# A change to a kernel

A Trainium2 kernel in raw Bass. Each change is traced through the code before it is run; then its result is given, and at the end why.

## The inputs

From the reference program:

~~~python
kernel_name = 'mk_gnn_ffn_d2_gnn_r16_f707b8'
~~~

The reference program's inputs, by name, type and shape:

~~~text
x: float32 [3125, 256]
src: int32 [100000]
dst: int32 [100000]
edge_attr_64: float32 [100000, 64]
L0_gnn_W1: float32 [320, 512]
L0_gnn_b1: float32 [512]
L0_gnn_W2: float32 [512, 256]
L0_gnn_b2: float32 [256]
L0_ffn_gate_w: float32 [256, 16]
L0_ffn_gate_b: float32 [16]
L0_ffn_w1: float32 [16, 256, 512]
L0_ffn_w2: float32 [16, 256, 512]
L0_ffn_w3: float32 [16, 512, 256]
L1_gnn_W: float32 [256, 256]
L1_gnn_b: float32 [256]
L1_ffn_attention_mask: float32 [8, 1, 1, 256]
L1_ffn_wr: float32 [256, 1]
L1_ffn_br: float32 [1]
L1_ffn_w1: float32 [256, 1024]
L1_ffn_b1: float32 [1024]
L1_ffn_w2: float32 [1024, 256]
L1_ffn_b2: float32 [256]
~~~

## The kernel

This version passes the check below. Parts that the changes do not touch are left out, as marked.

~~~python
from contextlib import ExitStack
import concourse.bass as bass
from concourse import mybir
ALU = mybir.AluOpType
ACT = mybir.ActivationFunctionType
AX = mybir.AxisListType
F32 = mybir.dt.float32
BF16 = mybir.dt.bfloat16
F16 = mybir.dt.float16
I32 = mybir.dt.int32
U32 = mybir.dt.uint32
N = 3125
NT = 25
D = 256
# ... lines 15 to 20 left out
SLP = 1920
# ... lines 22 to 24 left out
KR = 126
# ... lines 26 to 32 left out
NX = 16
HID = 512
NS = 64
# ... lines 36 to 43 left out
RG = 4
NAB = 8
AB0 = 2
NEV = 4
OHR = 8
# ... lines 49 to 54 stand in the diff
GROUPS = [list(range(a, min(a + 4, NT))) for a in range(0, NT, 4)]
COMB = [list(range(a, min(a + 2, NT))) for a in range(0, NT, 2)]
# ... lines 57 to 59 left out
NGR = len(GROUPS)
PASSES = [list(range(0, 10)), list(range(10, 19)), list(range(19, 25))]
PAIRS = [[p[i:i + 2] for i in range(0, len(p), 2)] for p in PASSES]
ALL_PAIRS = [pr for p in PAIRS for pr in p]
# ... lines 64 to 71 stand in the diff
        self.arena, self.at = arena, at
    def __call__(self, shape, dt=F32):
# ... lines 74 to 77 left out
        assert self.at + words <= HB, (self.at, words)
        v = self.arena[:, self.at:self.at + words]
        self.at += words
# ... lines 81 to 89 left out
class Lane:
    def __init__(self, e):
        self.e, self.got, self.n, self.at = e, {}, {}, None
    def wait_ge(self, sem, val):
        if val > self.got.get(sem.name, 0):
            self.e.wait_ge(sem, val)
            self.got[sem.name] = val
    def done(self, ins, sem):
        ins.then_inc(sem, 1)
        self.n[sem.name] = self.n.get(sem.name, 0) + 1
        self.at = (sem, self.n[sem.name])
        return self.at
    def hold(self):
        if self.at:
            self.wait_ge(*self.at)
def bc(ap, axis, n):
    v = ap.unsqueeze(axis)
    shape = list(v.shape)
    shape[axis] = n
    return v.broadcast_to(shape)
# ... lines 110 to 123 left out
def program(nc, x, src, dst, attr, gW1, gb1, gW2, gb2, gate_w, gate_b, ew1, ew2, ew3,
            cW, cb, amask, wr, br, fw1, fb1, fw2, fb2, out):
    ctx = ExitStack()
    with ctx:
        def sb(name, shape, dt=F32):
            return ctx.enter_context(nc.sbuf_tensor(name, shape, dt))
# ... lines 130 to 133 left out
        PS = [ctx.enter_context(nc.psum_tensor(f"ps{i}", [128, 512], F32)) for i in range(8)]
        X = sb("X", [128, NT, D])
        XB = sb("XB", [128, NT, D])
        ident = sb("ident", [128, 128])
        iof = sb("iof", [128, 128])
        iop = sb("iop", [128, 1])
        tri = sb("tri", [128, 128])
        ones = sb("ones", [128, 128])
        padc = sb("padc", [128, 1])
# ... lines 143 to 151 left out
        b2g = sb("b2g", [128, D])
        gw = sb("gw", [128, 2, NX])
        gb = sb("gb", [128, NX])
        cWT = sb("cWT", [128, 2, D])
        cbr = sb("cbr", [128, D])
        wrr = sb("wrr", [128, D])
        brr = sb("brr", [128, 1])
        fb1c = sb("fb1c", [128, 8])
        fb2r = sb("fb2r", [128, D])
# ... lines 161 to 167 left out
        top = sb("top", [128, NT, 2])
        tok_in = sb("tok_in", [128, NS], U32)
        epsc = sb("epsc", [128, 1])
        neg1 = sb("neg1", [1, PADS], I32)
        io16 = sb("io16", [128, NX])
        io25 = sb("io25", [128, NT])
        iob25 = sb("iob25", [128, NT], BF16)
# ... lines 175 to 180 stand in the diff
        gf = sb("gf", [128, 1], I32)
        gst = sb("gst", [128, 1])
        cf = sb("cf", [128, 7], I32)
# ... lines 184 to 188 left out
        cidx = sb("cidx", [128, NSB], U32)
# ... lines 190 to 192 left out
        yidx = sb("yidx", [128, KT], U32)
        tab = sb("tab", [128, 8, 15], I32)
# ... lines 195 to 198 left out
        ei = sb("ei", [128, NS], I32)
        newx = sb("newx", [128, NS], I32)
        tok_out = sb("tok_out", [128, NS], U32)
        arena = sb("arena", [128, HB])
        xt_d = nc.dram_tensor("xt_scr", [NT * 128, D], F32).ap()
        y2_d = nc.dram_tensor("y2_scr", [NT * 256, D], F32).ap()
        a_d = nc.dram_tensor("a_scr", [SL * 75 * 128], F16).ap()
        xh_d = nc.dram_tensor("xh_scr", [NT * 128, D], F32).ap()
# ... lines 207 to 211 left out
        ca = Cut(arena)
        azf = ca([512])
# ... lines 214 to 217 left out
        ca = Cut(arena, early + NQ * 65)
# ... lines 219 to 233 left out
        Di = Cut(arena, ca.at)([GE], I32)
        Df = Cut(arena, ca.at + GE)([GE])
# ... lines 236 to 242 left out
        TOP = HB - 3 * SLP
        io16j = Cut(arena, TOP - SLP // 2)([SLP], F16)
        assert ca.at <= TOP - SLP // 2
        ca = Cut(arena, TOP)
        Hg = ca([NSB, 128], I32)
        Dg = ca([NSB, 128], I32)
        Sg = ca([NSB, 128], I32)
        carry = Cut(arena, TOP - SLP // 2)([2, 65])
        cmpc = Cut(arena, TOP)([2, SLP], F16)
        prod = Cut(arena, TOP + SLP)([SLP])
        ub = Cut(arena, TOP + 2 * SLP)([SLP])
        Cf = Dg.bitcast(F32)
        Bf = Sg.bitcast(F32)
        ca = Cut(arena, 10240)
        cWn = ca([2, D])
        weights_at = ca.at
        assert early + NQ * 65 <= weights_at
# ... lines 260 to 291 stand in the diff
        yb = ca([4, D])
        ca2 = Cut(arena, ca.at)
        W3 = Cut(arena, 3072)([NW, 4, D])
        ca = Cut(arena)
        xsb = ca([4, D])
        xT = ca([2, D])
        hs = ca([HID])
        hid = ca([2, HID])
        assert ca.at <= 3072
# ... lines 301 to 307 stand in the diff
        ev3 = ew3.rearrange("e (k p) n -> p (e k) n", p=128)
        ohc = ca2([4 * OHR, 75, 2], BF16)
        ohb = ca2([4 * OHR, 128, 2], BF16)
        ohb_end = ca2.at
# ... lines 312 to 314 left out
        ca = Cut(arena)
# ... lines 316 to 318 left out
        assert HB - NAB * 640 + AB0 * 640 >= ohb_end
        gr = Cut(arena, ca.at)([RG * 2, 512])
        CT2 = ca([2, 2, 256])
        cz = ca([2, D])
        jk = ca([D])
        wsum = ca([NT])
        wm = ca([NT])
        ca = Cut(arena)
        XT3 = ca([2, 2, 512])
        HT3 = ca([8, 512])
        xg = ca([NR, D])
        ohr = ca([8, 128, 4], BF16)
        x3g = ca([NR, D])
        yz = ca([2, D])
# ... lines 333 to 357 left out
        st_dp, st_dc, st_zero, ld_D, ld_DS = (sem(n) for n in ("st_dp", "st_dc", "st_zero", "ld_D", "ld_DS"))
# ... lines 359 to 365 left out
        st_ys = sems("st_ys", 4)
        ld_g = sems("ld_g", RG)
# ... lines 368 to 370 left out
        g_iota = sem("g_iota")
# ... lines 372 to 385 left out
        def sync_program(eng):
# ... lines 387 to 395 left out
            e.wait_ge(g_iota, 1)
# ... lines 397 to 408 left out
            for d_, s_ in ((dc_d, dst), (sc_d, src)):
# ... lines 410 to 412 left out
                e.wait_ge(g_iota, 3)
                eng.dma_start(row(d_[NE:CH * 128]), padt[:, 0:CH * 128 - NE]).then_inc(st_dc, 16)
            e.wait_ge(v_goff, 1)
            for k in range(NQ):
                e.wait_ge(p_seg, k - RA + 1)
# ... lines 418 to 424 stand in the diff
                a, b = g[0], g[-1] + 1
                e.wait_ge(a_xh1, b)
                eng.dma_start(xt_d[a * 128:b * 128, :].rearrange("(t p) d -> p t d", p=128), XB[:, a:b, :]).then_inc(st_xt, 16)
            def expert_weights(i):
                s, m = i % NW, lane_slot(i)
                e.wait_ge(v_once, V_EI)
                e.wait_ge(v_once, V_SLOT)
                e.wait_ge(p_h2, i - NW + 1)
                fresh = eng.value_load(newx[0:1, m:m + 1], min_val=0, max_val=1)
                with eng.If(fresh):
                    r = eng.value_load(ei[0:1, m:m + 1], min_val=0, max_val=NX - 1)
                    eng.dma_start(W1[:, s, :, :], ev1[:, bass.ds(r * 2, 2), :]).then_inc(ld_e1[s], 16)
                    r = eng.value_load(ei[0:1, m:m + 1], min_val=0, max_val=NX - 1)
# ... lines 438 to 444 left out
                with eng.If(fresh):
                    r = eng.value_load(ei[0:1, m:m + 1], min_val=0, max_val=NX - 1)
# ... lines 447 to 473 left out
            for i in range(NS + 1):
                while i < NS and 2 * (m + 1) <= before_slot(i, 0):
                    adjacency_out(m)
                    m += 1
                if i and i - 1 + NW < NS:
                    expert_weights(i - 1 + NW)
                if i == NS - 2:
# ... lines 481 to 484 left out
                m += 1
            def pairs_in(g):
# ... lines 487 to 499 stand in the diff
                    e.wait_ge(st_y[g % NSY], 16 * (g // NSY))
                e.wait_ge(v_yl, b)
                eng.dma_start(y_d[a * 128:b * 128, :].rearrange("(t p) d -> p t d", p=128), yhl[:, a:b, :]).then_inc(st_y[g % NSY], 16)
            for g in range(RG):
                pairs_in(g)
            for g in range(len(COMB)):
                y_out(g)
                if g + RG < len(COMB):
                    pairs_in(g + RG)
# ... lines 509 to 518 left out
        def pool_program(eng):
            e = Lane(eng)
            def iota(ap, pattern, sem_, base=0, cm=0):
                eng.iota(ap, pattern=pattern, base=base, channel_multiplier=cm,
                         allow_small_or_imprecise_dtypes=True).then_inc(sem_, 1)
            eng.memset(neg1[:, :], -1).then_inc(g_iota, 1)
            eng.memset(azf, 0.0).then_inc(g_iota, 1)
            eng.memset(padt[:, :], PADNODE).then_inc(g_iota, 1)
            iota(iof[:, :], [[1, 128]], g_iota)
            iota(iop[:, :], [[0, 1]], g_iota, cm=1)
            iota(ioq, [[1, NQ]], g_iota)
            iota(ioh, [[1, NT]], g_iota)
            iota(ioc[:, :], [[128, 7]], g_iota, cm=1)
            iota(ioj[:, :], [[128, NSB]], g_iota, cm=1)
            iota(io16j, [[1, SLP]], g_iota)
            iota(m42[:, :], [[-3, 42]], g_iota, cm=1)
            iota(io16[:, :], [[1, NX]], g_iota)
            iota(io25[:, :], [[128, NT]], g_iota)
# ... lines 537 to 543 stand in the diff
            e.wait_ge(st_dp, 48)
            eng.indirect_dma_start(Di[0:NQ, :], None, dp_d.rearrange("(g c) -> g c", c=GE),
                                   bass.IndirectOffsetOnAxis(ap=gpi[0:NQ, 0:1], axis=0)).then_inc(ld_D, 16)
            e.wait_ge(v_once, V_IDX)
# ... lines 548 to 553 left out
            def tokens(i):
                m = lane_slot(i)
                e.wait_ge(v_once, V_IDS)
                e.wait_ge(st_xt, 16 * NGR)
                e.wait_ge(p_xT, i - 3)
                eng.indirect_dma_start(xsb[:, i % 4, :], None, xt_d,
                                       bass.IndirectOffsetOnAxis(ap=tok_in[:, m:m + 1], axis=0)).then_inc(ld_xs[i % 4], 16)
            for i in range(4):
                tokens(i)
            for i in range(NS):
                if i + 4 < NS:
                    tokens(i + 4)
                m = lane_slot(i)
# ... lines 567 to 573 stand in the diff
                e.wait_ge(p_k, k - NYV + 1)
                for i in range(NEV):
# ... lines 576 to 578 left out
            def results(g):
# ... lines 580 to 582 left out
                eng.dma_start(x3_d[a * 128:b * 128, :].rearrange("(t p) d -> p t d", p=128), X[:, a:b, :]).then_inc(st_x3, 16)
                f = min(b, NT - 1)
                if a < f:
                    eng.dma_start(out[a * 128:f * 128, :].rearrange("(t p) d -> p t d", p=128), X[:, a:f, :]).then_inc(st_out, 16)
                if b == NT:
                    eng.dma_start(out[(NT - 1) * 128:N, :], X[0:N - (NT - 1) * 128, NT - 1, :]).then_inc(st_out, 16)
            for pr in ALL_PAIRS:
                results(pr)
            def pull(r, into, frm, sem_):
                e.wait_ge(v_once, V_GID)
# ... lines 593 to 601 left out
            for r in range(NR):
                e.wait_ge(v_y, r + 1)
                e.wait_ge(v_once, V_SID)
                e.wait_ge(st_out, 16 * (NP_ + 1))
                eng.indirect_dma_start(
                    out, bass.IndirectOffsetOnAxis(ap=sid[:, r:r + 1], axis=0), x3g[:, r, :], None,
                    bounds_check=N - 1, oob_is_err=False).then_inc(st_fin, 16)
        def scalar_program(eng):
            e = Lane(eng)
            e.wait_ge(ld_cf, 128)
            eng.dma_start(X[:, 0:NT - 1, :], x[0:(NT - 1) * 128, :].rearrange("(t p) d -> p t d", p=128)).then_inc(ld_x, 16)
            e.wait_ge(v_pad, 4)
            eng.dma_start(X[0:N - (NT - 1) * 128, NT - 1, :], x[(NT - 1) * 128:N, :]).then_inc(ld_x, 16)
# ... lines 615 to 618 left out
            eng.dma_start(b2g[:, :], row(gb2).broadcast_to([128, D])).then_inc(ld_w0, 16)
            eng.dma_start(gw[:, :, :], gate_w.rearrange("(k p) n -> p k n", p=128)).then_inc(ld_w0, 16)
            eng.dma_start(gb[:, :], row(gate_b).broadcast_to([128, NX])).then_inc(ld_w0, 16)
            eng.dma_start(cbr[:, :], row(cb).broadcast_to([128, D])).then_inc(ld_w1, 16)
            eng.dma_start(wrr[:, :], wr.rearrange("d o -> o d").broadcast_to([128, D])).then_inc(ld_w1, 16)
            eng.dma_start(brr[:, :], br.rearrange("(a n) -> a n", a=1).broadcast_to([128, 1])).then_inc(ld_w1, 16)
            eng.dma_start(fb1c[:, :], fb1.rearrange("(c p) -> p c", p=128), allow_slow_non_contiguous=True).then_inc(ld_w1, 16)
            eng.dma_start(fb2r[:, :], row(fb2).broadcast_to([128, D])).then_inc(ld_w1, 16)
# ... lines 627 to 632 left out
            e.wait_ge(v_once, V_IDX)
            for m in range(NQ):
# ... lines 635 to 644 left out
                if 44 <= m < 44 + NT:
                    t = m - 44
                    e.wait_ge(v_once, V_NM0)
                    e.wait_ge(a_sum, t + 1)
                    eng.activation(XB[:, t, :], X[:, t, :], ACT.Square, bias=nm[:, t:t + 1],
                                   accum_out=mv[:, t, 1:2]).then_inc(a_sq, 1)
                if m == 44 + NT:
                    e.wait_ge(a_sq, NT)
                    eng.activation(rs[:, :], mv[:, :, 1], ACT.Sqrt, bias=epsc[:, 0:1], scale=1.0 / D).then_inc(a_rs0, 1)
                if 84 <= m < 84 + NT:
                    e.wait_ge(v_once, V_SHIFT0)
# ... lines 656 to 658 left out
            def turned(gi):
                if gi < NGR:
                    n = 128 * len(GROUPS[gi])
# ... lines 662 to 665 left out
            def gate_in(gi, c):
                if 0 <= gi < NGR:
                    n = 128 * len(GROUPS[gi])
                    e.wait_ge(p_gt, 2 * gi + c + 1)
# ... lines 670 to 679 stand in the diff
                    n = 128 * len(GROUPS[gi])
                    for c in range(4):
                        e.wait_ge(p_hid, 4 * gi + c + 1)
                        if gi > 1:
                            e.wait_ge(p_out, GROUPS[gi - 2][-1] + 1)
# ... lines 685 to 688 left out
                if 0 < gi <= NGR:
                    g = GROUPS[gi - 1]
# ... lines 691 to 696 left out
                    for t in g:
                        normalize(t, a_xh1)
# ... lines 699 to 707 stand in the diff
            eng.dma_start(f2, fw2.rearrange("(k p) n -> p k n", p=128)).then_inc(ld_f, 16)
            for h in range(2):
# ... lines 710 to 720 left out
            def adjacency(first, end):
                for h in range(2 * first, 2 * end):
# ... lines 723 to 731 left out
            for i in range(NS):
# ... lines 733 to 739 left out
            e.wait_ge(v_once, V_DEG)
            eng.activation(dinv[:, :], dinv[:, :], ACT.Sqrt).then_inc(a_deg, 1)
            for gi, g in enumerate(COMB):
# ... lines 743 to 745 left out
                e.wait_ge(st_xt, 16 * NGR)
                e.wait_ge(v_nm2, gi + 1)
                for t in g:
                    normalize(t, a_xn)
                    e.wait_ge(a_xn, t + 1)
                    e.wait_ge(p_y, NS)
                    e.wait_ge(p_h2, NS)
# ... lines 753 to 787 left out
        def vector_program(eng):
            e = Lane(eng)
            def own(ins):
                e.done(ins, v_own)
            def stats(t, sem_):
                e.hold()
                own(eng.bn_stats(st6[:, t, :], X[:, t, :]))
                e.hold()
                e.done(eng.bn_aggr(mv[:, t, :], st6[:, t, :]), sem_)
            def shift(a, b, sem_):
                e.hold()
                own(eng.reciprocal(rs[:, a:b], rs[:, a:b]))
# ... lines 800 to 803 left out
            e.done(eng.memset(srci[:, EL:EC], PADNODE), v_pad)
            e.done(eng.memset(X[:, NT - 1, :], 0.0), v_pad)
# ... lines 806 to 814 stand in the diff
            own(eng.memset(gf[0:1, :], 0))
            e.hold()
            own(eng.tensor_scalar(gf[:, :], gf[:, :], 7, None, ALU.logical_shift_right))
            e.hold()
            own(eng.tensor_tensor(gst[:, :], gf[:, :], iop[:, :], ALU.add))
            e.hold()
            e.done(eng.tensor_scalar(cmpg[0:NG, :], ioq[0:NG, :], gst[0:NG, 0:1], None, ALU.is_ge), v_cmp)
# ... lines 822 to 825 left out
            e.done(eng.scalar_tensor_tensor(hp128[0:NQ, :], iop[0:NQ, :], 1.0, gq[0:NQ, :], ALU.mult, ALU.subtract), v_once)
            own(eng.tensor_scalar(tmp, PS[7][:, 0:NQ], -1.0, None, ALU.add))
            e.hold()
            e.done(eng.tensor_scalar(goff, tmp, 128.0, float(LASTROW), ALU.mult, ALU.min), v_goff)
            own(eng.tensor_tensor(hq, ioq, tmp, ALU.subtract))
            e.hold()
            own(eng.tensor_scalar(hp128[0:NQ, :], hp128[0:NQ, :], 128.0, None, ALU.mult))
            own(eng.tensor_tensor(keep[:, 1:NQ], hq[:, 1:NQ], hq[:, 0:NQ - 1], ALU.is_equal))
# ... lines 834 to 908 left out
            for k in range(0, NQ, 2):
# ... lines 910 to 917 left out
                e.done(eng.tensor_tensor(lo[:, s:s + 2, :, 0:64], r1f[:, s:s + 2, :, :], r1b[:, s:s + 2, :, :, 1],
                                         ALU.subtract), v_lo)
                if k == 40:
                    e.wait_ge(a_sum, NT)
                    e.hold()
                    e.done(eng.tensor_scalar(nm[:, :], mv[:, :, 0], -1.0, None, ALU.mult), v_once)
                if k == 80:
                    e.wait_ge(a_rs0, 1)
                    e.hold()
                    own(eng.reciprocal(rs[:, :], rs[:, :]))
                    e.hold()
                    e.done(eng.tensor_tensor(nm[:, :], nm[:, :], rs[:, :], ALU.mult), v_once)
# ... lines 930 to 934 left out
            for g in GROUPS:
# ... lines 936 to 939 left out
                own(eng.tensor_scalar(cn[:, a:b], agg[:, a:b, 64], 1.0, None, ALU.max))
                e.hold()
# ... lines 942 to 965 stand in the diff
                    e.wait_ge(ld_w0, 16 * 7)
                    for t in g:
                        e.wait_ge(a_xh0, t + 1)
                        own(eng.tensor_tensor(X[:, t, :], X[:, t, :], b2g[:, :], ALU.add))
                    for t in g:
                        e.wait_ge(p_out, t + 1)
                        e.hold()
                        e.done(eng.tensor_tensor(X[:, t, :], X[:, t, :], PS[2 + 3 * (t % 2)][:, 0:256], ALU.add), v_x1)
# ... lines 974 to 976 left out
                if 0 <= gi - 2 < NGR:
                    g = GROUPS[gi - 2]
# ... lines 979 to 986 stand in the diff
                    e.hold()
                    own(eng.scalar_tensor_tensor(Cf, Dg, 25.0, Hg, ALU.mult, ALU.add))
# ... lines 989 to 1029 stand in the diff
            e.hold()
            own(eng.tensor_scalar(ei[:, :], io64f[:, :], float(NX - 1), None, ALU.min))
            e.hold()
            own(eng.tensor_tensor(newx[:, 1:NS], ei[:, 1:NS], ei[:, 0:NS - 1], ALU.not_equal))
            e.hold()
# ... lines 1035 to 1078 stand in the diff
                o = 4 * (g % OHR)
                cols = [c[:, 8 * g:8 * g + 8].rearrange("p (g r) -> p g r", r=2) for c in (CB, BB)]
                own(eng.tensor_tensor(ohc[:, o:o + 4, :, :], bc(iob2[:, 0:75, :], 1, 4), bc(cols[0], 2, 75), ALU.is_equal))
                e.done(eng.tensor_tensor(ohb[:, o:o + 4, :, :], bc(iob2[:, :, :], 1, 4), bc(cols[1], 2, 128), ALU.is_equal),
# ... lines 1083 to 1088 left out
            def count_step(c):
                if c < NCS:
                    e.wait_ge(p_deg, c - 3)
                    o = 4 * (c % 4)
                    own(eng.tensor_tensor(ohh[:, o:o + 4, :, :], bc(iob2[:, 0:NT, :], 1, 4),
                                          bc(shi[:, 8 * c:8 * c + 8].rearrange("p (g r) -> p g r", r=2), 2, NT), ALU.is_equal))
                    e.done(eng.tensor_tensor(ohl[:, o:o + 4, :, :], bc(iob2[:, :, :], 1, 4),
# ... lines 1096 to 1101 stand in the diff
                if i < NS:
                    make_until(before_slot(i + 1, 0))
# ... lines 1104 to 1108 left out
                if i:
                    e.wait_ge(p_y, i)
                    if i > 4:
                        e.wait_ge(st_ys[(i - 1) % 4], 16 * ((i - 1) // 4))
                    e.done(eng.tensor_copy(yb[:, (i - 1) % 4, :], PS[6][:, 0:256]), v_yb)
                if i < NS:
# ... lines 1115 to 1117 left out
                if 2 * i == NCS + 2:
# ... lines 1119 to 1121 left out
                    e.done(eng.tensor_tensor(dinv[:, NT - 1:NT], dinv[:, NT - 1:NT], padc[:, :], ALU.add), v_once)
            e.wait_ge(a_deg, 1)
            e.done(eng.reciprocal(dinv[:, :], dinv[:, :]), v_once)
            for gi in range(len(COMB) + 1):
# ... lines 1126 to 1132 stand in the diff
                        for t in g:
                            e.done(eng.scalar_tensor_tensor(X[:, t, :], gr[:, 2 * (gi % RG) + t - a, 256 * j:256 * j + 256],
                                                            top[:, t, j:j + 1], X[:, t, :], ALU.mult, ALU.add), v_c2)
                    e.hold()
                    for t in g:
                        own(eng.bn_stats(st6[:, t, :], X[:, t, :]))
# ... lines 1139 to 1141 left out
                if gi:
                    for t in COMB[gi - 1]:
                        e.wait_ge(a_yh, t + 1)
                        e.done(eng.scalar_tensor_tensor(yhl[:, t, 256:512], XB[:, t, :], YS, yhl[:, t, 0:256],
                                                        ALU.mult, ALU.subtract), v_yl)
                if gi < len(COMB):
                    e.wait_ge(a_rs2, gi + 1)
                    own(eng.reciprocal(rs[:, a:b], rs[:, a:b]))
# ... lines 1150 to 1153 left out
            def conv_pair(q):
# ... lines 1155 to 1165 left out
                for t in pr:
# ... lines 1167 to 1170 left out
                    e.done(eng.tensor_tensor(X[:, t, :], X[:, t, :], XB[:, t, :], ALU.add), v_res)
            q = 0
            for n in range(len(PASSES)):
# ... lines 1174 to 1179 left out
                for i, t in enumerate(PASSES[n]):
# ... lines 1181 to 1191 left out
            own(eng.tensor_scalar(jk[:, 0:1], padc[:, :], -1.0, 1.0, ALU.mult, ALU.add))
            own(eng.tensor_scalar(jk[:, 1:2], padc[:, :], -3.0e38, None, ALU.mult))
            def pads_last(ap):
# ... lines 1195 to 1201 stand in the diff
            e.done(eng.tensor_scalar(vv, wm, 0.0, 0.0, ALU.is_ge, ALU.add, accum_out=cnt3[:, 0:1]), v_cnt3)
            e.wait_ge(p_tot, 1)
            own(eng.tensor_scalar(one[:, 2:3], PS[5][:, 0:1], float(KEEP), None, ALU.is_lt))
            e.hold()
            own(eng.tensor_scalar(one[:, 0:1], one[:, 2:3], -2.0, 1.0, ALU.mult, ALU.add))
            own(eng.tensor_scalar(one[:, 1:2], one[:, 2:3], float(N - 2 * KEEP + 1), float(KEEP), ALU.mult, ALU.add))
# ... lines 1208 to 1212 left out
            for r, sh in enumerate(SHIFTS):
# ... lines 1214 to 1217 left out
                own(eng.tensor_tensor(cmp3[:, 0:n, :], bc(vv, 1, n), bc(cand.bitcast(F32)[:, 0:n], 2, NT), ALU.is_ge))
                e.hold()
                e.done(eng.tensor_reduce(cnt3[:, 0:n], cmp3[:, 0:n, :], AX.X, ALU.add), v_cnt3)
                e.wait_ge(p_tot, r + 2)
                own(eng.tensor_scalar(hit[:, 0:n], PS[5][:, 0:n], one[:, 1:2], 0.0, ALU.is_ge, ALU.add,
# ... lines 1223 to 1291 left out
        def tensor_program(eng):
            e = Lane(eng)
            e.wait_ge(v_cmp, 1)
            e.wait_ge(v_once, V_CST)
            eng.matmul(PS[6][0:NQ, 0:1], cmpg[0:NG, :], ones[0:NG, 0:1], start=True, stop=True)
            eng.matmul(PS[7][:, 0:NQ], ones[0:NG, :], cmpg[0:NG, :], start=True, stop=True).then_inc(p_once, 1)
# ... lines 1298 to 1303 left out
            e.wait_ge(v_once, V_DF)
# ... lines 1305 to 1314 left out
            e.wait_ge(v_once, V_IDX)
# ... lines 1316 to 1342 left out
            def gate_in(gi, c):
                if 0 <= gi < NGR:
                    e.wait_ge(a_xh1, GROUPS[gi][-1] + 1)
# ... lines 1346 to 1349 left out
            for gi in range(NGR + 2):
                if gi < NGR:
                    n, s = 128 * len(GROUPS[gi]), gi % 2
                    for c in range(4):
                        z = PS[3 + c % 2]
                        e.wait_ge(a_ht, 4 * gi + c - 1)
                        e.wait_ge(a_xt, GROUPS[gi][-1] + 1)
# ... lines 1357 to 1364 left out
                if 0 < gi <= NGR:
                    g, s = GROUPS[gi - 1], (gi - 1) % 2
                    for j, t in enumerate(g):
# ... lines 1368 to 1377 left out
                if gi > NGR:
                    gate_in(gi - 2, 0)
                    gate_in(gi - 2, 1)
                if 0 <= gi - 2 < NGR:
                    g = GROUPS[gi - 2]
                    e.wait_ge(v_lg, gi - 2)
                    for j, t in enumerate(g):
                        for c in range(2):
                            e.wait_ge(a_xt1, 2 * (gi - 2) + c + 1)
                            ins = eng.matmul(PS[6][:, NX * j:NX * j + NX], XT1[:, c, j * 128:(j + 1) * 128], gw[:, c, :],
# ... lines 1388 to 1396 stand in the diff
            e.wait_ge(v_x1, NT)
            for h in range(2):
# ... lines 1399 to 1404 left out
            e.wait_ge(a_ct, NGR)
            for a in range(2):
                for b in range(2):
# ... lines 1408 to 1419 stand in the diff
                e.wait_ge(a_xT, i)
                e.wait_ge(a_cols, 8)
                eng.transpose(PS[4][:, 0:128], xsb[:, i % 4, 0:128], ident[:, :])
                eng.transpose(PS[4][:, 128:256], xsb[:, i % 4, 128:256], ident[:, :]).then_inc(p_xT, 1)
            def adjacency(first, end):
                for g in range(first, end):
                    e.wait_ge(a_cw, 1)
                    e.wait_ge(v_onehot, g + 1)
                    for x_ in range(2):
                        h = 2 * g + x_
                        e.wait_ge(a_adj, h - 2)
                        for r in range(4 * x_, 4 * x_ + 4):
# ... lines 1432 to 1504 left out
            e.wait_ge(v_yb, NS)
            for n, tiles in enumerate(PASSES):
                for k in range(KT):
# ... lines 1508 to 1510 left out
                    for i, t in enumerate(tiles):
# ... lines 1512 to 1518 left out
                        lhs = ab[0:KR, (o + AB0) % NAB, i * 128:(i + 1) * 128]
# ... lines 1520 to 1530 left out
            def total(r):
# ... lines 1532 to 1534 left out
                eng.matmul(PS[5][:, 0:n], ones[:, :], cnt3[:, 0:n], start=True, stop=True).then_inc(p_tot, 1)
            for r in range(9):
                total(r)
            e.wait_ge(v_once, V_TWO)
            eng.matmul(PS[5][:, 0:2 * NT], tri[:, :], two, start=True, stop=True)
            eng.matmul(PS[6][:, 0:2 * NT], ones[:, :], two, start=True, stop=True).then_inc(p_once, 1)
            e.wait_ge(v_once, V_RID)
# ... lines 1542 to 1556 left out
            for gi, g in enumerate(GROUPS3):
# ... lines 1558 to 1567 left out
                for j, r in enumerate(g):
                    z = PS[(5, 6, 2, 7)[r % 4]][:, 0:256]
                    e.wait_ge(v_y, r - 3)
                    e.wait_ge(v_once, V_SID)
# ... lines 1572 to 1601 left out
~~~

## The check

Each version is built for the chip and then run in the instruction-level simulator with its race detector on. The run must end, and the outputs must be finite and agree with the reference within bounds. A version can fail by a data race, a semaphore race, a deadlock, NaN or inf, wrong values, a read of memory that it has not written, or a refusal by the build. The simulator fills memory that was never written with NaN and refuses most reads of bytes that still belong to an earlier tile.

## Change 1, to the kernel above

~~~diff
--- before.py
+++ after.py
@@ -49,6 +49,7 @@
 ABANK = (5, 7, 1)
 XT_AT = 86
 NCS = EC // 8
+OHS = ((0, 9), (9, 18), (18, NT))
 G0 = 4
 HB = 28600
 SHIFTS = (27, 23, 19, 15, 11, 7, 3, 0)
@@ -64,8 +65,8 @@
 NP_ = len(ALL_PAIRS)
 TBANK = [7] * 10 + [7, 0, 1]
 OBANK = [3] * 5 + [6] * 5 + [6, 2, 7]
-(V_CST, V_STA, V_DF, V_IDX, V_NM0, V_SHIFT0, V_COLS, V_M, V_EI, V_SLOT, V_IDS, V_DEG, V_DINV, V_TWO, V_RID, V_GID,
- V_SID) = range(1, 18)
+(V_CST, V_STA, V_DF, V_IDX, V_NM0, V_SHIFT0, V_COLS, V_M, V_SLOT, V_SLOT1, V_SLOT2, V_EI, V_IDS, V_DEG, V_DINV, V_TWO, V_RID,
+ V_GID, V_SID) = range(1, 20)
 P_STA, P_UB, P_POS, P_CW, P_IDS, P_TWO, P_RID = range(1, 8)
 class Cut:
     def __init__(self, arena, at=0):
@@ -175,6 +176,11 @@
         iob4 = sb("iob4", [128, 128, 4], BF16)
         iob2 = sb("iob2", [128, 128, 2], BF16)
         io64 = sb("io64", [128, NS])
+        iop1 = sb("iop1", [128, 1])
+        iotk = sb("iotk", [128, NT, 2], BF16)
+        notfirst = sb("notfirst", [128, NX, NT], BF16)
+        upto = sb("upto", [128, 128], BF16)
+        onesb = sb("onesb", [128, 128], BF16)
         io64f = sb("io64f", [128, NS])
         ones16 = sb("ones16", [128, 128], F16)
         padt = sb("padt", [1, 128], I32)
@@ -260,32 +266,28 @@
         CT = ca([2, 512])
         XT1 = ca([2, 512])
         lg = ca([NT, NX])
-        ex = ca([NT, NX])
+        ex = ca([NT, 2])
         mx = ca([NT, 8])
         mi = ca([NT, 8], U32)
-        sm = ca([NT])
         HT = ca([2, 4, 512])
         mlp_end = ca.at
         ca = Cut(arena, mlp_end)
         sm2 = ca([NT])
-        idf = ca([NT, 2])
-        M = ca([NT * 2, NX])
-        pos = ca([NT * 2, NX])
-        tot = ca([NT * 2, NX])
-        inc = ca([NX, NT * 2])
-        one50 = ca([NT * 2])
-        til = ca([NX, NT])
-        nt = ca([NX])
+        idb = ca([NT, 2], BF16)
+        M = ca([NX, NT, 2], BF16)
+        inc = ca([NX, NT])
+        place = ca([NX, NT, 2])
+        full = ca([NX], I32)
         end = ca([NX])
         base = ca([NX])
         slot = ca([NT * 2])
         cmp = ca([NS, NX])
         iv = ca([2, NT * 2], I32)
         sv = ca([2, NT, 2], BF16)
-        two_p = ca([NT, 2], BF16)
-        idv = idf.rearrange("p t k -> p (t k)")
-        Mf = M.rearrange("p a e -> p (a e)")
-        posf, totf = pos.rearrange("p a e -> p (a e)"), tot.rearrange("p a e -> p (a e)")
+        Mk = M.rearrange("p e t k -> p (e t) k")
+        incf = inc.rearrange("p e t -> p (e t)")
+        notf = notfirst.rearrange("p e t -> p (e t)")
+        assert ca.at <= TOP
         ca = Cut(arena, weights_at)
         W1 = ca([NW, 2, HID])
         W2 = ca([NW, 2, HID])
@@ -301,7 +303,7 @@
         ohs = Cut(arena, 3072)([NT, 128, 2], BF16)
         mov = Cut(arena, 3072 + NT * 128)([NT * 2, 64, 2], BF16)
         ca3 = Cut(arena, 3072 + NT * 256)
-        ids1, ids2, ids3 = ca3([NS]), ca3([NS]), ca3([NS], U32)
+        ids1, ids2, ids3 = ca3([NS]), ca3([NS]), ca3([NS])
         assert ca3.at <= 10240
         ev1 = ew1.rearrange("e (k p) n -> p (e k) n", p=128)
         ev2 = ew2.rearrange("e (k p) n -> p (e k) n", p=128)
@@ -418,7 +420,8 @@
                 r = eng.value_load(goff[0:1, k:k + 1], min_val=0, max_val=LASTROW)
                 eng.dma_start(ring[:, k % RA, :], attr_v[bass.ds(r, 128), :]).then_inc(ld_ring[k % RA], 16)
                 if k == 40:
-                    eng.dma_start(y2_d[2 * N:NT * 256, :].rearrange("(p r) d -> p (r d)", r=2), azf[0:NT * 128 - N, :]).then_inc(st_zero, 16)
+                    for j in range(2):
+                        eng.dma_start(y2_d[j * NT * 128 + N:(j + 1) * NT * 128, :], azf[0:NT * 128 - N, 0:D]).then_inc(st_zero, 16)
             e.wait_ge(v_agg, NGR)
             eng.dma_start(cWn, cW.rearrange("(k p) n -> p k n", p=128)).then_inc(ld_cw, 16)
             for g in GROUPS:
@@ -487,13 +490,15 @@
                 a, b = COMB[g][0], COMB[g][-1] + 1
                 for i in range(4):
                     e.wait_ge(st_ys[i], 16 * (NS // 4))
-                e.wait_ge(st_zero, 16)
+                e.wait_ge(st_zero, 32)
                 e.wait_ge(p_y, NS)
                 e.wait_ge(p_adj, SL // 4)
                 if g >= RG:
                     e.wait_ge(v_c2, 2 * (COMB[g - RG][-1] + 1))
-                eng.dma_start(gr[:, 2 * (g % RG):2 * (g % RG) + b - a, :],
-                              y2_d[a * 256:b * 256, :].rearrange("(t p r) d -> p t (r d)", p=128, r=2)).then_inc(ld_g[g % RG], 16)
+                for j in range(2):
+                    eng.dma_start(gr[:, 2 * (g % RG):2 * (g % RG) + b - a, j * D:(j + 1) * D],
+                                  y2_d[(j * NT + a) * 128:(j * NT + b) * 128, :].rearrange("(t p) d -> p t d", p=128)
+                                  ).then_inc(ld_g[g % RG], 16)
             def y_out(g):
                 a, b = COMB[g][0], COMB[g][-1] + 1
                 if g >= NSY:
@@ -537,7 +542,12 @@
             iota(iob25[:, :], [[1, NT]], g_iota)
             iota(iob4[:, :, :], [[1, 128], [0, 4]], g_iota)
             iota(iob2[:, :, :], [[1, 128], [0, 2]], g_iota)
-            iota(io64[:, :], [[1, NS]], g_iota)
+            iota(io64[:, :], [[128, NS]], g_iota)
+            iota(iop1[:, :], [[0, 1]], g_iota, base=1, cm=1)
+            iota(iotk[:, :, :], [[1, NT], [NT, 2]], g_iota)
+            eng.memset(notfirst[:, :, :], 1.0).then_inc(g_iota, 1)
+            e.wait_ge(g_iota, 21)
+            eng.memset(notfirst[:, :, 0:1], 0.0).then_inc(g_iota, 1)
             iota(tab[:, 7, :], [[1, 15]], g_iota, base=1)
             iota(late[:, :], [[128, NR]], g_iota, cm=1)
             e.wait_ge(v_once, V_STA)
@@ -567,7 +577,7 @@
                 e.wait_ge(v_yb, i + 1)
                 eng.indirect_dma_start(
                     y2_d, bass.IndirectOffsetOnAxis(ap=tok_out[:, m:m + 1], axis=0), yb[:, i % 4, :], None,
-                    bounds_check=2 * N - 1, oob_is_err=False).then_inc(st_ys[i % 4], 16)
+                    bounds_check=NT * 256 - 1, oob_is_err=False).then_inc(st_ys[i % 4], 16)
             for k in range(KT):
                 for g in range((y_rows(k) - 1) // 256 + 1):
                     e.wait_ge(st_y[g % NSY], 16 * (g // NSY + 1))
@@ -670,10 +680,6 @@
                     if gi:
                         e.wait_ge(p_gm, GROUPS[gi][0])
                     eng.activation(XT1[:, c, 0:n], PS[c][:, 0:n], ACT.Identity).then_inc(a_xt1, 1)
-            def top_exp(gi):
-                a, b = GROUPS[gi][0], GROUPS[gi][-1] + 1
-                e.wait_ge(v_ex, gi + 1)
-                eng.activation(ex[:, a:b, :], ex[:, a:b, :], ACT.Exp).then_inc(a_exp, 1)
             turned(0)
             for gi in range(NGR + 2):
                 if gi < NGR:
@@ -699,9 +705,8 @@
                 if gi > NGR:
                     gate_in(gi - 2, 0)
                     gate_in(gi - 2, 1)
-                if gi > 2:
-                    top_exp(gi - 3)
-            top_exp(NGR - 1)
+            e.wait_ge(v_ex, 1)
+            eng.activation(ex, ex, ACT.Exp).then_inc(a_exp, 1)
             e.wait_ge(p_out, NT)
             e.wait_ge(p_hid, 4 * NGR)
             eng.dma_start(f1, fw1.rearrange("(k p) n -> p k n", p=128)).then_inc(ld_f, 16)
@@ -806,9 +811,11 @@
             own(eng.memset(ones16[:, :], 1.0))
             own(eng.memset(ones[:, :], 1.0))
             own(eng.memset(epsc[:, :], LNEPS))
-            e.wait_ge(g_iota, 17)
+            e.wait_ge(g_iota, 22)
             own(eng.tensor_scalar(ident[:, :], iof[:, :], iop[:, 0:1], None, ALU.is_equal))
             own(eng.tensor_scalar(tri[:, :], iof[:, :], iop[:, 0:1], None, ALU.is_gt))
+            own(eng.memset(onesb[:, :], 1.0))
+            own(eng.tensor_scalar(upto[:, :], iof[:, :], iop[:, 0:1], -1.0, ALU.is_le, ALU.mult))
             e.done(eng.tensor_scalar(padc[:, :], iop[:, :], float(N - (NT - 1) * 128), None, ALU.is_ge), v_once)
             e.wait_ge(ld_gf, 32)
             e.hold()
@@ -942,24 +949,6 @@
                 own(eng.reciprocal(cn[:, a:b], cn[:, a:b]))
                 e.hold()
                 e.done(eng.tensor_tensor(agg[:, a:b, 0:64], agg[:, a:b, 0:64], bc(cn[:, a:b], 2, 64), ALU.mult), v_agg)
-            def two_best(gi):
-                a, b = GROUPS[gi][0], GROUPS[gi][-1] + 1
-                e.hold()
-                own(eng.tensor_reduce(sm[:, a:b], lg[:, a:b, :], AX.X, ALU.max))
-                e.hold()
-                e.done(eng.tensor_tensor(ex[:, a:b, :], lg[:, a:b, :], bc(sm[:, a:b], 2, NX), ALU.subtract), v_ex)
-                e.wait_ge(a_exp, gi + 1)
-                own(eng.tensor_reduce(sm[:, a:b], ex[:, a:b, :], AX.X, ALU.add))
-                e.hold()
-                own(eng.reciprocal(sm[:, a:b], sm[:, a:b]))
-                e.hold()
-                own(eng.tensor_tensor(ex[:, a:b, :], ex[:, a:b, :], bc(sm[:, a:b], 2, NX), ALU.mult))
-                e.hold()
-                for t in range(a, b):
-                    own(eng.max(mx[:, t, :], ex[:, t, :]))
-                e.hold()
-                for t in range(a, b):
-                    own(eng.max_index(mi[:, t, :], mx[:, t, :], ex[:, t, :]))
             for gi in range(NGR + 2):
                 if 0 < gi <= NGR:
                     g = GROUPS[gi - 1]
@@ -979,8 +968,12 @@
                     e.wait_ge(p_gm, g[-1] + 1)
                     e.done(eng.tensor_tensor(lg[:, g[0]:g[-1] + 1, :], PS[6][:, 0:NX * len(g)].rearrange("p (t x) -> p t x", x=NX),
                                              bc(gb[:, :], 1, len(g)), ALU.add), v_lg)
-                if gi > 2:
-                    two_best(gi - 3)
+                    e.hold()
+                    for t in g:
+                        own(eng.max(mx[:, t, :], lg[:, t, :]))
+                    e.hold()
+                    for t in g:
+                        own(eng.max_index(mi[:, t, :], mx[:, t, :], lg[:, t, :]))
                 if gi == 3:
                     e.wait_ge(ld_DS, 16 * 2 * NSB)
                     own(eng.tensor_scalar(Hg, Sg, 7, None, ALU.logical_shift_right))
@@ -989,41 +982,50 @@
                     own(eng.scalar_tensor_tensor(Bf, Hg, -128.0, Sg, ALU.mult, ALU.add))
                     e.hold()
                     e.done(eng.tensor_tensor(Cf, Cf, bc(n75[:, :], 2, 128), ALU.add), v_once)
-            two_best(NGR - 1)
-            e.hold()
-            own(eng.tensor_tensor(sm2, mx[:, :, 0], mx[:, :, 1], ALU.add))
-            e.hold()
-            own(eng.reciprocal(sm2, sm2))
-            e.hold()
-            own(eng.tensor_tensor(top[:, :, :], mx[:, :, 0:2], bc(sm2, 2, 2), ALU.mult))
-            own(eng.tensor_copy(idf, mi[:, :, 0:2]))
-            e.hold()
-            own(eng.scalar_tensor_tensor(idf[:, NT - 1, :], bc(padc[:, 0], 1, 2), 100.0, idf[:, NT - 1, :], ALU.mult, ALU.add))
-            e.hold()
-            e.done(eng.tensor_tensor(M, bc(io16[:, :], 1, NT * 2), bc(idv, 2, NX), ALU.is_equal), v_once)
-            own(eng.tensor_scalar(two_p[:, :, 0], iof[:, 0:NT], 0.0, iop[:, 0:1], ALU.mult, ALU.add))
-            e.hold()
-            own(eng.tensor_scalar(two_p[:, :, 1], two_p[:, :, 0], 2.0, 2.0, ALU.mult, ALU.add))
-            e.hold()
-            own(eng.tensor_scalar(two_p[:, :, 0], two_p[:, :, 1], -1.0, None, ALU.add))
+            e.hold()
+            own(eng.tensor_copy(idb, mi[:, :, 0:2]))
+            e.hold()
+            own(eng.scalar_tensor_tensor(idb[:, NT - 1, :], bc(padc[:, 0], 1, 2), 100.0, idb[:, NT - 1, :], ALU.mult, ALU.add))
+            e.hold()
+            e.done(eng.tensor_tensor(M, bc(iob2[:, 0:NX, :], 2, NT), bc(idb, 1, NX), ALU.is_equal), v_once)
+            e.done(eng.tensor_tensor(ex, mx[:, :, 0:2], bc(mx[:, :, 0], 2, 2), ALU.subtract), v_ex)
             e.wait_ge(p_once, P_POS)
-            for b in range(2):
-                own(eng.tensor_copy(posf[:, 400 * b:400 * b + 400], PS[b][:, 0:400]))
-                own(eng.tensor_copy(totf[:, 400 * b:400 * b + 400], PS[2 + b][:, 0:400]))
-            own(eng.memset(one50, 1.0))
-            e.hold()
-            for x_ in range(NX):
-                own(eng.tensor_tensor_scan(inc[:, x_, :], one50, tot[:, :, x_], 0.0, ALU.mult, ALU.add))
-            e.hold()
-            own(eng.tensor_tensor(til, bc(inc[:, :, NT * 2 - 1], 2, NT), bc(io25[:, :], 1, NX), ALU.is_gt))
-            e.hold()
-            own(eng.tensor_reduce(nt, til, AX.X, ALU.add))
-            e.hold()
-            own(eng.tensor_tensor_scan(end, one50[:, 0:NX], nt, 0.0, ALU.mult, ALU.add))
-            e.hold()
-            own(eng.tensor_tensor(base, end, nt, ALU.subtract))
-            e.hold()
-            own(eng.tensor_scalar(base, base, 128.0, None, ALU.mult))
+            own(eng.tensor_tensor_scan(incf, notf, PS[1][:, 0:NX * NT], 0.0, ALU.mult, ALU.add))
+            e.hold()
+            own(eng.tensor_scalar(full, inc[:, :, NT - 1], 127.0, None, ALU.add))
+            e.hold()
+            own(eng.tensor_scalar(full, full, -128, None, ALU.bitwise_and))
+            own(eng.tensor_tensor(incf, incf, PS[0][:, 0:NX * NT], ALU.add))
+            e.hold()
+            own(eng.tensor_tensor_scan(end, ones[:, 0:NX], full, 0.0, ALU.mult, ALU.add))
+            e.hold()
+            own(eng.tensor_tensor(base, end, full, ALU.subtract))
+            e.hold()
+            own(eng.tensor_tensor(inc, inc, bc(base, 2, NT), ALU.add))
+            e.hold()
+            own(eng.tensor_tensor(place, M, bc(inc, 3, 2), ALU.mult))
+            e.hold()
+            own(eng.tensor_reduce(slot, place.rearrange("p e t k -> p (t k) e"), AX.X, ALU.add))
+            e.hold()
+            own(eng.scalar_tensor_tensor(slot[:, NT * 2 - 2:NT * 2], bc(padc[:, 0], 1, 2), 100000.0,
+                                         slot[:, NT * 2 - 2:NT * 2], ALU.mult, ALU.add))
+            e.hold()
+            own(eng.tensor_copy(iv[:, 0, :], slot))
+            e.hold()
+            own(eng.tensor_scalar(iv[:, 1, :], iv[:, 0, :], 7, None, ALU.logical_shift_right))
+            e.hold()
+            own(eng.tensor_scalar(iv[:, 0, :], iv[:, 0, :], 127, None, ALU.bitwise_and))
+            e.hold()
+            own(eng.tensor_copy(sv.rearrange("p c t k -> p c (t k)"), iv))
+            e.hold()
+            own(eng.tensor_tensor(mov[:, NT:2 * NT, :, :], bc(iob2[:, 0:64, :], 1, NT), bc(sv[:, 1, :, :], 2, 64), ALU.is_equal))
+            e.hold()
+            own(eng.tensor_scalar(mov[:, 0:NT, :, :], mov[:, NT:2 * NT, :, :], iop1[:, 0:1], None, ALU.mult))
+            e.hold()
+            own(eng.tensor_tensor(mov[:, NT:2 * NT, :, :], mov[:, NT:2 * NT, :, :], bc(iotk[:, :, :], 2, 64), ALU.mult))
+            for a, b in OHS:
+                e.done(eng.tensor_tensor(ohs[:, a:b, :, :], bc(iob2[:, :, :], 1, b - a), bc(sv[:, 0, a:b, :], 2, 128), ALU.is_equal),
+                       v_once)
             own(eng.tensor_tensor(cmp, bc(io64[:, :], 2, NX), bc(end, 1, NS), ALU.is_ge))
             e.hold()
             own(eng.tensor_reduce(io64f[:, :], cmp, AX.X, ALU.add))
@@ -1035,44 +1037,19 @@
             for m in LANE0[0:2]:
                 own(eng.memset(newx[:, m:m + 1], 1))
             e.done(eng.memset(newx[:, LANE0[2]:LANE0[2] + 1], 1), v_once)
-            e.hold()
-            own(eng.tensor_tensor(pos, pos, inc.rearrange("p e a -> p a e"), ALU.add))
-            e.hold()
-            own(eng.tensor_tensor(pos, pos, tot, ALU.subtract))
-            e.hold()
-            own(eng.tensor_tensor(pos, pos, bc(base, 1, NT * 2), ALU.add))
-            e.hold()
-            own(eng.tensor_tensor(pos, pos, M, ALU.mult))
-            e.hold()
-            own(eng.tensor_reduce(slot, pos, AX.X, ALU.add))
-            e.hold()
-            own(eng.scalar_tensor_tensor(slot[:, NT * 2 - 2:NT * 2], bc(padc[:, 0], 1, 2), 100000.0,
-                                         slot[:, NT * 2 - 2:NT * 2], ALU.mult, ALU.add))
-            e.hold()
-            own(eng.tensor_copy(iv[:, 0, :], slot))
-            e.hold()
-            own(eng.tensor_scalar(iv[:, 1, :], iv[:, 0, :], 7, None, ALU.logical_shift_right))
-            e.hold()
-            own(eng.tensor_scalar(iv[:, 0, :], iv[:, 0, :], 127, None, ALU.bitwise_and))
-            e.hold()
-            own(eng.tensor_copy(sv.rearrange("p c t k -> p c (t k)"), iv))
-            e.hold()
-            own(eng.tensor_tensor(mov[:, NT:2 * NT, :, :], bc(iob2[:, 0:64, :], 1, NT), bc(sv[:, 1, :, :], 2, 64), ALU.is_equal))
-            own(eng.tensor_tensor(ohs[:, :, :, :], bc(iob2[:, :, :], 1, NT), bc(sv[:, 0, :, :], 2, 128), ALU.is_equal))
-            e.hold()
-            own(eng.tensor_tensor(mov[:, 0:NT, :, :], mov[:, NT:2 * NT, :, :], bc(two_p, 2, 64), ALU.mult))
-            e.hold()
-            e.done(eng.tensor_tensor(mov[:, NT:2 * NT, :, :], mov[:, NT:2 * NT, :, :], bc(iob2[:, 0:NT, :], 2, 64), ALU.mult), v_once)
             e.wait_ge(p_once, P_IDS)
-            own(eng.tensor_copy(ids1, PS[0][:, 0:64]))
-            e.hold()
-            own(eng.scalar_tensor_tensor(ids1, PS[0][:, 64:128], 256.0, ids1, ALU.mult, ALU.add))
-            e.hold()
-            own(eng.tensor_scalar(ids3, ids1, -1.0, 0.0, ALU.add, ALU.max))
+            own(eng.tensor_copy(ids1, PS[2][:, 0:64]))
+            e.hold()
+            own(eng.scalar_tensor_tensor(ids1, PS[2][:, 64:128], 128.0, ids1, ALU.mult, ALU.add))
+            e.hold()
+            own(eng.tensor_scalar(ids2, ids1, float(NT * 128 + 1), float(NT * 128), ALU.is_ge, ALU.mult))
+            e.hold()
+            own(eng.tensor_tensor(ids3, ids1, ids2, ALU.subtract))
+            e.hold()
+            e.done(eng.tensor_scalar(tok_in[:, :], ids3, -1.0, 0.0, ALU.add, ALU.max), v_once)
             own(eng.tensor_scalar(ids2, ids1, 0.0, 100000.0, ALU.is_equal, ALU.mult))
             e.hold()
-            own(eng.tensor_scalar(tok_in[:, :], ids3, 1, None, ALU.logical_shift_right))
-            e.done(eng.scalar_tensor_tensor(tok_out[:, :], ids1, -1.0, ids2, ALU.add, ALU.add), v_once)
+            own(eng.scalar_tensor_tensor(tok_out[:, :], ids1, -1.0, ids2, ALU.add, ALU.add))
             def onehots(g):
                 e.wait_ge(a_cols, 8)
                 e.wait_ge(p_adj, 2 * (g - OHR + 1))
@@ -1096,6 +1073,12 @@
                                              bc(slo[:, 8 * c:8 * c + 8].rearrange("p (g r) -> p g r", r=2), 2, 128),
                                              ALU.is_equal), v_ohl)
             make_until(OHR)
+            e.wait_ge(a_exp, 1)
+            own(eng.tensor_tensor(sm2, ex[:, :, 0], ex[:, :, 1], ALU.add))
+            e.hold()
+            own(eng.reciprocal(sm2, sm2))
+            e.hold()
+            own(eng.tensor_tensor(top[:, :, :], ex, bc(sm2, 2, 2), ALU.mult))
             for c in range(4):
                 count_step(c)
             for i in range(NS + 1):
@@ -1126,7 +1109,7 @@
                 if gi < len(COMB):
                     g = COMB[gi]
                     a, b = g[0], g[-1] + 1
-                    e.wait_ge(ld_g[gi % RG], 16 * (gi // RG + 1))
+                    e.wait_ge(ld_g[gi % RG], 32 * (gi // RG + 1))
                     for j in range(2):
                         if j:
                             e.wait_ge(v_c2, 2 * a + len(g))
@@ -1195,7 +1178,7 @@
                 e.hold()
                 own(eng.scalar_tensor_tensor(ap[:, NT - 1:NT], ap[:, NT - 1:NT], jk[:, 0:1], jk[:, 1:2], ALU.mult, ALU.add))
             pads_last(wm)
-            e.wait_ge(g_iota, 19)
+            e.wait_ge(g_iota, 24)
             for r in range(7):
                 own(eng.tensor_scalar(tab[:, r, :], tab[:, 7, :], SHIFTS[r], None, ALU.logical_shift_left))
             e.hold()
@@ -1388,9 +1371,9 @@
                                              start=(c == 0), stop=(c == 1))
                         ins.then_inc(p_gm, 1)
             e.wait_ge(v_once, V_M)
-            for (b, lhs) in ((0, tri), (2, ones)):
-                eng.matmul(PS[b][:, 0:400], lhs[:, :], Mf[:, 0:400], start=True, stop=True)
-                ins = eng.matmul(PS[b + 1][:, 0:400], lhs[:, :], Mf[:, 400:800], start=True, stop=True)
+            for b, lhs in ((1, onesb), (0, upto)):
+                for k in range(2):
+                    ins = eng.matmul(PS[b][:, 0:NX * NT], lhs[:, :], Mk[:, :, k], start=(k == 0), stop=(k == 1))
             ins.then_inc(p_once, 1)
             e.wait_ge(v_once, V_COLS)
             e.wait_ge(a_ht, 4 * NGR)
@@ -1408,12 +1391,13 @@
                     ins = eng.transpose(PS[7][:, b * 256 + a * 128:b * 256 + a * 128 + 128],
                                         cWn[:, a, b * 128:(b + 1) * 128], ident[:, :])
             ins.then_inc(p_once, 1)
-            e.wait_ge(v_once, V_SLOT)
-            for t in range(NT):
-                for j in range(2):
-                    ins = eng.matmul(PS[0][:, 0:128].rearrange("p (c m) -> p c m", c=2), ohs[:, t, :, j],
-                                     mov.rearrange("p (c t) m j -> p t c m j", c=2)[:, t, :, :, j],
-                                     start=(t == 0 and j == 0), stop=(t == NT - 1 and j == 1))
+            for q, (a, b) in enumerate(OHS):
+                e.wait_ge(v_once, (V_SLOT, V_SLOT1, V_SLOT2)[q])
+                for t in range(a, b):
+                    for j in range(2):
+                        ins = eng.matmul(PS[2][:, 0:128].rearrange("p (c m) -> p c m", c=2), ohs[:, t, :, j],
+                                         mov.rearrange("p (c t) m j -> p t c m j", c=2)[:, t, :, :, j],
+                                         start=(t == 0 and j == 0), stop=(t == NT - 1 and j == 1))
             ins.then_inc(p_once, 1)
             def tokens_turned(i):
                 e.wait_ge(ld_xs[i % 4], 16 * (i // 4 + 1))
~~~

### Trace

**Step 1. The diff in order.**
- `OHS` splits 25 tiles into (0,9), (9,18), (18,25). The `V_` list gains `V_SLOT1`, `V_SLOT2`, and `V_EI` moves after them.
- New SBUF tensors: `iop1`, `iotk`, `notfirst`, `upto`, `onesb`.
- Arena: `ex` shrinks to `[NT, 2]`, `sm` goes; `idb`, `M`, `inc`, `place`, `full` replace older buffers. `ids3` becomes F32.
- Sync: zeroing of `y2_d` in two DMAs (`st_zero` 32); `pairs_in` in two DMAs (`ld_g` 32 per trip).
- Pool: iotas and memsets, a `g_iota` wait for 21 (the vector engine's waits become 22 and 24); scatter bound 6399.
- Scalar: `top_exp` per group becomes one Exp after `v_ex` 1.
- Vector: constants; `two_best` replaced by max on `lg`; new position arithmetic; ids from PS[2]; `top` computed after `make_until(OHR)`.
- Tensor: positions into PS[1], PS[0]; ids into PS[2] in three parts.

**Step 2. `v_once` numbers.** `V_M` = 8 is signalled by `M`. The three `ohs` writes signal 9, 10, 11. The `newx` memset signals 12 = `V_EI`. `tok_in` signals 13 = `V_IDS`. The vector order agrees with the list, and `V_DEG` follows at 14.

**Step 3. `g_iota`.** Counting in the printed order: three memsets, then iof, iop, ioq, ioh, ioc, ioj, io16j, m42, io16, io25 give 13; iob25, iob4, iob2, io64 give 17. `iop1`, `iotk` and the first `notfirst` memset give 20. The next line is `e.wait_ge(g_iota, 21)`, one higher. The old vector wait was 17 and the old total 19 with `tab` and `late`. Lines 537 to 543 stand in the diff, but line 536 is not shown whole: the printed kernel ends at io25 and the hunk starts with `iob25`.

**Step 4. Correction of the count.** The hunk starts at old line 537 with `iob25` and the kernel prints consecutively up to `io25`. Recount: neg1, azf, padt (3); iof 4, iop 5, ioq 6, ioh 7, ioc 8, ioj 9, io16j 10, m42 11, io16 12, io25 13, iob25 14, iob4 15, iob2 16, io64 17. That matches the old 17. New: iop1 18, iotk 19, notfirst 20, and only the second memset makes 21. Is `e.wait_ge(g_iota, 21)` therefore a self-wait that never ends?**Step 5. Testing that wait.** The numbers are anchored three ways in the code before the change. Sync waits 1 for `neg1` and 3 for `padt`, which are the first and third increments. Vector waited 17 for `io64`, the 17th. Vector waited 19 for `tab` and `late`, the 18th and 19th. So no unprinted line adds to `g_iota` among these; the line numbers 524 to 543 are also all accounted for by printed lines and the hunk.

After the change the diff adds exactly four increments: `iop1` (18), `iotk` (19), the whole `notfirst` memset (20) and the `notfirst[:, :, 0:1]` memset. The wait stands between the third and the fourth:

`eng.memset(notfirst[:, :, :], 1.0).then_inc(g_iota, 1)`
`e.wait_ge(g_iota, 21)`
`eng.memset(notfirst[:, :, 0:1], 0.0).then_inc(g_iota, 1)`

At the wait Pool has issued 20 increments. `Lane.wait_ge` skips a wait only when `got` already covers it; Pool has waited on nothing yet, so 21 is emitted. The 21st increment is behind the wait on the same queue. No other hunk adds an increment of `g_iota`, so Pool stops here for ever.

**Step 6. What hangs with it.** The vector program reaches `e.wait_ge(g_iota, 22)` before `ident` and `V_CST`. The value stays at 20, so `V_CST`, `v_cmp` and `goff` never come. Tensor waits `v_cmp`, and sync waits `v_goff`. Even with Pool's wait passed, the total would be 21 after the second memset and 23 after `late`, while the later wait asks 24. All three constants are one above the increments present.

**Step 7. Position arithmetic, for the rest.** `upto` is minus one where the column index is at most the partition, so PS[0] holds minus the count from partition m upward. The inclusive scan of PS[1] plus PS[0] gives the exclusive rank. `notfirst` zero at t = 0 restarts the scan per expert. `full` rounds up to 128, `base = end - full`, and `cmp` compares 128·i with `end`. Ids are p + 1 + 128·(t + 25k); subtracting 3200 when the id is at least 3201 recovers the token. The bf16 values reach 128 at most and are exact. This closes.

**Step 8. Combine and zero rows.** Rows j·3200 + 3125 to (j+1)·3200 are 75 rows, twice, with `st_zero` 32. `pairs_in` adds 32 per trip and vector waits `32 * (gi // RG + 1)`; only full counts are used. `tok_out` follows the `V_IDS` signal, but the hold after the `sm2` add waits on a `v_own` count that includes it, before any `v_yb`.

**Step 9. Lifetime of `ex`.** CT starts at `weights_at` = 10752; XT1 ends at 12800, `lg` at 13200, `ex` at 13250. W1 also starts at 10752 with 1024 words per slot, so `ex` lies in 12800 to 13824, the range of W1 slot 2 (or of W2 slot 0 if NW is 2). The W1 load shown waits on `V_EI`, `V_SLOT` and `p_h2`. `top` now reads `ex` after `make_until(OHR)`, later than `V_EI` and `V_IDS`. Nothing printed orders that read before the load. Left-out sync lines might, so this is a probable data race, but it lies far behind the stop of step 5.

**Step 10. Weighing.** The Pool self-wait occurs on every schedule, near the start, before any token is routed. The possible race on `ex` needs progress that never comes. The forecast is a hang: Pool waits for 21 with 20 increments available, and the vector engine waits for 22.

Verdict before the run: it deadlocks (chance of passing: 4 in 100).

### Result

The version deadlocked.

~~~text
DeadlockException: Deadlock detected!
simulate(): machine quiescent with 13 timeline(s) still parked — deadlock:
  Core 0: PL waits for an instruction of its own.
  The program has branches, so an instruction said to be still to come may never run.
  Core 0: PL is stuck at I-7680 (Memset, kernel.py:550): g_iota (Sem173) is 20 and must be >= 21. PL I-7680 (Memset, kernel.py:550) would add 1, but PL is stuck at it; 2 more instructions would add to it.
  Core 0: PE is stuck at I-15038 (EventSemaphore, just before kernel.py:1279): v_cmp (Sem206) is 0 and must be >= 1. DVE I-11236 (TensorScalarPtr, kernel.py:828) would add 1, but comes 9 instructions after I-11223, where DVE is stuck; 7 more instructions would add to it.
  Core 0: SP is s
~~~

## Trying a fix

Step 5 found it: PL's I-7680 at kernel.py:550 finds g_iota 20, needs 21. Two more increments follow it, total 23, so the waits for 22 and 24 drop by one too. Step 9's likely ex race is closed by keeping ex in top.

~~~diff
--- before.py
+++ after.py
@@ -267,5 +267,5 @@
         XT1 = ca([2, 512])
         lg = ca([NT, NX])
-        ex = ca([NT, 2])
+        ex = top[:, :, :]
         mx = ca([NT, 8])
         mi = ca([NT, 8], U32)
@@ -547,5 +547,5 @@
             iota(iotk[:, :, :], [[1, NT], [NT, 2]], g_iota)
             eng.memset(notfirst[:, :, :], 1.0).then_inc(g_iota, 1)
-            e.wait_ge(g_iota, 21)
+            e.wait_ge(g_iota, 20)
             eng.memset(notfirst[:, :, 0:1], 0.0).then_inc(g_iota, 1)
             iota(tab[:, 7, :], [[1, 15]], g_iota, base=1)
@@ -812,5 +812,5 @@
             own(eng.memset(ones[:, :], 1.0))
             own(eng.memset(epsc[:, :], LNEPS))
-            e.wait_ge(g_iota, 22)
+            e.wait_ge(g_iota, 21)
             own(eng.tensor_scalar(ident[:, :], iof[:, :], iop[:, 0:1], None, ALU.is_equal))
             own(eng.tensor_scalar(tri[:, :], iof[:, :], iop[:, 0:1], None, ALU.is_gt))
@@ -1179,5 +1179,5 @@
                 own(eng.scalar_tensor_tensor(ap[:, NT - 1:NT], ap[:, NT - 1:NT], jk[:, 0:1], jk[:, 1:2], ALU.mult, ALU.add))
             pads_last(wm)
-            e.wait_ge(g_iota, 24)
+            e.wait_ge(g_iota, 23)
             for r in range(7):
                 own(eng.tensor_scalar(tab[:, r, :], tab[:, 7, :], SHIFTS[r], None, ALU.logical_shift_left))
~~~

Each wait now names the increment it needs: 20 for the whole memset, 21 for its first column, 23 after late. The exponentials live in top, outside the weights' arena, with a_exp and the holds ordering the in-place steps. Later arena tiles move down 50 words. The main risk is a second fault in the routing that the stop hid, or a clash of sm2 with the one-hot tiles, which depends on the unprinted NW. Chance of passing: 77 in 100.

The patched version passed the check.

The run confirms that 20, 21 and 23 can all be met and that, with `ex` in `top`, the check finds no further fault behind the stop; the patched version was not run on a chip. The patch cures the deadlock and gives up no part of the change. The `ex` hunk guessed at left-out sync lines and the unprinted `NW`: no run tested it alone, so neither the race nor the need for the move is proven.

## Why change 1 failed

The deciding rule is arithmetic in the code: a queue that waits for a count which only its own later instruction can complete never gets there. Before the change Pool did not wait on `g_iota` in the printed lines, and the waits of the other engines named increments that Pool could always issue.

A chip would hang too: the PSUM page of the Trainium skill calls the GpSimd queue strict FIFO, and its hang guide names unsatisfiable semaphore waits as a cause. Not run on a chip.

The trace in hindsight. The trace's forecast of a deadlock was right, and steps 4 and 5 decided it.

Step 3 is false in "line 536 is not shown whole": that line is the printed `io25` iota, and step 4's recount uses it. Step 7 is false in "The bf16 values reach 128 at most and are exact": a pad token's slot is 100000, so `sv` receives 100000 >> 7 = 781, which bf16 rounds. That does no harm, since the rounded value still matches none of the 64 slot tiles. The counts 9 to 13 on `v_once` in step 2 and the `ex` range 13200 to 13250 in step 9 recompute.

Step 9's race rested on left-out sync lines and the unprinted `NW`, as it said. The runs do not settle it: the failing version stopped before that point, and the patched version passed with `ex` already moved into `top`.

To carry over. When a change inserts instructions that increment a counted semaphore and a wait on that semaphore in the same queue, count, from the first one, the increments that can come without passing the wait, those of other queues included, and recount every later threshold against the increments that it needs.
